# A change to a kernel

A Trainium2 kernel in raw Bass. Each change is traced through the code before it is run; then its result is given, and at the end why.

## The inputs

From the reference program:

~~~python
kernel_name = 'mk_xattn_seq_d2_seqx_r8_e5b3ff'
~~~

The reference program's inputs, by name, type and shape:

~~~text
x: float32 [8, 56, 256]
ctx_2048: float32 [8, 1500, 256]
mask_BxS2_bf1: bool [8, 1500]
L0_xattn_ln1_scale: float32 [256]
L0_xattn_ln1_offset: float32 [256]
L0_xattn_wq1: float32 [256, 2048]
L0_xattn_bq1: float32 [2048]
L0_xattn_wk1: float32 [256, 2048]
L0_xattn_bk1: float32 [2048]
L0_xattn_wv1: float32 [256, 2048]
L0_xattn_bv1: float32 [2048]
L0_xattn_wo1: float32 [2048, 256]
L0_xattn_bo1: float32 [256]
L0_xattn_bias_k1: float32 [1, 1, 16, 128]
L0_xattn_bias_v1: float32 [1, 1, 16, 128]
L0_xattn_ln2_scale: float32 [256]
L0_xattn_ln2_offset: float32 [256]
L0_xattn_wq2: float32 [256, 2048]
L0_xattn_bq2: float32 [2048]
L0_xattn_wk2: float32 [256, 2048]
L0_xattn_bk2: float32 [2048]
L0_xattn_wv2: float32 [256, 2048]
L0_xattn_bv2: float32 [2048]
L0_xattn_wo2: float32 [2048, 256]
L0_xattn_bo2: float32 [256]
L0_xattn_bias_k2: float32 [1, 1, 16, 128]
L0_xattn_bias_v2: float32 [1, 1, 16, 128]
L0_xattn_ln_mlp_scale: float32 [256]
L0_xattn_ln_mlp_offset: float32 [256]
L0_xattn_w_fc1: float32 [256, 1024]
L0_xattn_b_fc1: float32 [1024]
L0_xattn_w_fc2: float32 [1024, 256]
L0_xattn_b_fc2: float32 [256]
L1_xattn_Wq: float32 [256, 256]
L1_xattn_Wk: float32 [256, 256]
L1_xattn_Wv: float32 [256, 256]
L1_xattn_Wo: float32 [256, 256]
L1_xattn_ln_gamma: float32 [256]
L1_xattn_ln_beta: float32 [256]
L1_xattn_gate: float32 [1]
~~~

## The kernel

This version passes the check below. Parts that the changes do not touch are left out, as marked.

~~~python
from contextlib import ExitStack
import concourse.bass as bass
from concourse import mybir
ALU = mybir.AluOpType
ACT = mybir.ActivationFunctionType
F32 = mybir.dt.float32
F16 = mybir.dt.float16
BF16 = mybir.dt.bfloat16
U8 = mybir.dt.uint8
AX_X = mybir.AxisListType.X
B, Q, D, T, H, F = 8, 56, 256, 1500, 16, 1024
P = 128
DC = D // P
NQ = B * Q
R = H * Q
RT = R // P
# ... lines 17 to 19 left out
TILES = B * RT
QP = NQ // 4
NB = 3
CW = T // NB
TPB = NT // NB
# ... lines 25 to 52 left out
WINDOWS = [sorted({r // WR for r in (s * P, s * P + P - 1)}) for s in range(RT)]
# ... lines 54 to 71 left out
def build(nc, x_t, ctx_nat, ctx_t, ctx_p, mask, pack, vrows, gate, wq, wk, wv, wo, wkv2, wq2, wo2, w1, w2, scratch, out):
    es = ExitStack()
    with es:
        def sb(name, shape, dt=F32):
            return es.enter_context(nc.sbuf_tensor(name, shape, dt))
        def sem(name):
            return es.enter_context(nc.semaphore(name))
# ... lines 79 to 85 left out
        core = sb("core", [P, (VSLOTS + KSLOTS) * UNIT // 2 + probT_bytes // 4])
# ... lines 87 to 112 left out
        nmax = core[:, at:at + 2].rearrange("p (i n) -> p i n", i=2)
# ... lines 114 to 140 left out
        tokrow = rowbuf[:, 0:R].bitcast(F16).rearrange("p (i r) -> p i r", i=2)
# ... lines 142 to 148 left out
        one = sb("one", [P, 1], F16)
        epsc = sb("epsc", [P, 2])
        warm = sb("warm", [P, 1])
        mx3 = sb("mx3", [P, 2, 4])
# ... lines 153 to 176 left out
        SC = es.enter_context(nc.psum_tensor("SC", [P, 6 * 512], F32))
        S = [SC[:, i * 512:(i + 1) * 512] for i in range(NB)]
        TB = [SC[:, i * 512:(i + 1) * 512] for i in (3, 4)]
        M = SC[:, 5 * 512:6 * 512]
        PV = [es.enter_context(nc.psum_tensor(f"PV{i}", [P, 512], F32)) for i in range(2)]
        rs = S[0][:, 8:8 + NQ]
        VAR = [S[0], TB[0]]
# ... lines 184 to 233 left out
        h_ready = sem("h_ready")
        x_ready = sem("x_ready")
        q_mm = sem("q_mm")
        qp_mm = sem("qp_mm")
        qp_hi = sem("qp_hi")
        qp_lo = sem("qp_lo")
        tok_scores = sem("tok_scores")
        tok_ready = sem("tok_ready")
        tokrow_full = [sem(f"tokrow_full{k}") for k in range(2)]
        split_hi = sem("split_hi")
        m_mm = sem("m_mm")
        m_hi = sem("m_hi")
        m_lo = sem("m_lo")
        w_hi = sem("w_hi")
        w_lo = sem("w_lo")
        in_qo = sem("in_qo")
        aq_mm = sem("aq_mm")
        aq_hi = sem("aq_hi")
        aq_lo = sem("aq_lo")
        qbd_ready = sem("qbd_ready")
        mask_sum = sem("mask_sum")
# ... lines 255 to 260 stand in the diff
        pv_done = sem("pv_done")
        ph_hi = sem("ph_hi")
        ph_lo = sem("ph_lo")
        pth_full = [sem(f"pth_full{k}") for k in range(2)]
        ptl_full = [sem(f"ptl_full{k}") for k in range(2)]
        av_hi = sem("av_hi")
        av_lo = sem("av_lo")
        av_full = [sem(f"av_full{k}") for k in range(2)]
        rinv_ready = sem("rinv_ready")
        scale_ready = sem("scale_ready")
        ptok_done = sem("ptok_done")
        tok_turned = sem("tok_turned")
        tok_moved = sem("tok_moved")
        tok_out = sem("tok_out")
        tok_in = sem("tok_in")
        ptok_hi = sem("ptok_hi")
        ptok_pad = sem("ptok_pad")
        ptok_ready = sem("ptok_ready")
        tok_hi = sem("tok_hi")
        stats_done = sem("stats_done")
        ln_step = sem("ln_step")
        ln_step2 = sem("ln_step2")
# ... lines 283 to 294 left out
        q_lo = sem("q_lo")
# ... lines 296 to 307 left out
        W_Q, W_O = [], []
        for l in range(2):
# ... lines 310 to 313 left out
            W_O.append(len(chunks))
# ... lines 315 to 334 left out
        def slot_units(y):
            b, s = divmod(y, RT)
            return [NT * (b + 1) + j for j in SLOT_UNITS[s] if 0 <= y and NT * (b + 1) + j < NT * B]
        def at_slot(table, y):
            b, s = divmod(y, RT)
            if s not in table:
                return None
            back, w = table[s]
            return (b + back, w) if 0 <= b + back < B else None
        def unit_bank(n, y):
            if n < FIRST_MLP_UNIT:
                return (M, S[1], PV[0][:, :], PV[1][:, :])[n % 4]
            if n < PRE_UNITS:
                return (M, S[1])[n % 2]
            return (TB + [M])[n % NB]
        def unit_out(n, half):
            v, k = n % VSLOTS * UNIT, (VSLOTS + n % KSLOTS) * UNIT
            both = core16[:, v:v + 2 * (k - v)].rearrange("p (i n) -> p i n", i=2)[:, :, 0:UNIT]
            return both.rearrange("p i (h s d) -> p i h s d", h=H, s=2)[:, :, :, half, :]
        def unit_in(bank):
            return bank.rearrange("p (i h d) -> p i h d", i=2, h=H)
        def values(n, w):
            v = n % VSLOTS * UNIT
            return core16[:, v + w * P:v + (w + 1) * P]
        def scores_of(y):
            return SC[:, 0:T]
        def col(name, c):
            a = PACK[name] + c
            return pk[:, a:a + 1]
        SETS = ((S[0], S[1], S[2]), (TB[0], TB[1], M))
# ... lines 365 to 373 stand in the diff
        @block.sync
        def _(sp):
            def weights(lo, hi):
                for n in range(lo, hi):
                    if n >= 4:
                        sp.wait_ge(w_lo, 2 * (n - 3))
                    src = chunks[n][0]
                    sp.dma_start(wring[:, n % 4, 0:src.shape[1]], src).then_inc(w_full[n % 4], 16)
            def piece(l, b, k, natural):
                if l < 2:
                    n = 8 * (B * l + b) + (4 if natural else 0) + k
                    if n >= 4:
                        sp.wait_ge(stage_free, n - 3)
                    if B * l + b > B and not natural:
                        sp.wait_ge(stats_done, 4 * (b - 1) + k + 1)
                else:
                    sp.wait_ge(stage_free, 16 * B + 4 * b + k - 3)
                    if b == 0:
                        sp.wait_ge(stats_done, 4 * (B - 1) + k + 1)
                if natural:
                    src = ctx_nat[b, :, k * JP * D:(k + 1) * JP * D]
                    dst = stage[:, k, :]
                elif l == 2:
# ... lines 397 to 403 left out
            def token_row(l, b):
                g = B * l + b
                if g > 1:
                    sp.wait_ge(score_ready, 3 * RT * (g - 1))
                sp.wait_ge(tok_ready, l + 1)
                for n in range(4):
                    part, i = divmod(n, 2)
                    sp.dma_start(tokrow[n:n + 1, b % 2, :].rearrange("p (h q) -> p h q", h=H),
                                 tok_hl[part * H:(part + 1) * H, i, b * Q:(b + 1) * Q]).then_inc(tokrow_full[b % 2], 16)
            def mask_load(b):
                if b > 0:
                    sp.wait_ge(mask_ready, b)
                sp.dma_start(mask8[:, :], mask[b:b + 1, :].broadcast_to([P, T])).then_inc(mask_full, 16)
            def turn_high(t):
                i = t % 2
                sp.wait_ge(ph_hi, t + 1)
                if t >= 2:
                    sp.wait_ge(pv_done, t - 1)
                sp.dma_start_transpose(pT[:, i, 0:NT, :], ph[:, i, 0:TC]).then_inc(pth_full[i], 16)
            def turn_low(t):
                i = t % 2
                sp.wait_ge(ph_lo, t + 1)
                sp.dma_start_transpose(pT[:, i, NT:2 * NT, :], ph[:, i, TC:2 * TC]).then_inc(ptl_full[i], 16)
            def turn_average(t):
                g, s = divmod(t, RT)
                i = t % 2
                sp.wait_ge(av_lo, t + 1)
# ... lines 431 to 438 stand in the diff
                if s == 0 and 1 <= g and g + 1 < 2 * B + 1:
                    piece((g + 1) // B, (g + 1) % B, 3, False)
                if g == 2 * B - 1 and s == 3:
                    sp.wait_ge(pv_done, RT * g)
                    sp.dma_start(kvraw, wkv2.rearrange("p (c e) -> p c e", c=DC)).then_inc(in_kv, 16)
            def turn_keys(g):
                b, k = divmod(g, PIECES)
                sp.wait_ge(m_lo, 3 * g + 3)
                if b >= 2:
                    sp.wait_ge(as_score, RT * (b - 1))
                at = (VSLOTS + 3 * g % KSLOTS) * UNIT
                o = kst[:, b % 2, k * JP:(k + 1) * JP, :, :].rearrange("p j w t -> p (j w) t")
                sp.dma_start_transpose(o, core16[:, at:at + JP * UNIT]).then_inc(kt_full[g % 2], 16)
            def turn_audio(y):
                b, s = divmod(y, RT)
                i = y % 2
                sp.wait_ge(aph_hi, y + 1)
                if b > 0:
                    sp.wait_ge(apv_done, NW * (b - 1) + LAST_WINDOW[s] + 1)
                sp.dma_start_transpose(probT[:, 0:NT, s * P:(s + 1) * P], aph[:, i, 0:TC]).then_inc(apth_full[i], 16)
                sp.wait_ge(aph_lo, y + 1)
                sp.dma_start_transpose(probT[:, NT:2 * NT, s * P:(s + 1) * P], aph[:, i, TC:2 * TC])\
# ... lines 461 to 465 left out
                sp.wait_ge(tok_out, 16 * (l + 1))
                sp.wait_ge(ptok_pad, 1)
                for r in TOK_ROWS:
                    sp.dma_start(ptok[r:r + H, :].rearrange("p (b q) -> p b q", b=B),
                                 scratch.rearrange("(b h q) -> h b q", b=B, h=H)).then_inc(tok_in, 16)
            def attention(l):
                t0 = TILES * l
                token_row(l, 0)
                token_row(l, 1)
                for x in range(TILES + LAG + 1):
                    b, s = divmod(x, RT)
                    if 1 <= x <= TILES:
                        turn_high(t0 + x - 1)
                    if 1 <= x <= TILES:
                        turn_low(t0 + x - 1)
                    if x == TILES + LAG - 1:
                        token_probs_out(l)
                    if x == TILES + LAG:
                        token_probs_in(l)
                    if x > LAG:
                        turn_average(t0 + x - LAG - 1)
                    if x < TILES:
# ... lines 488 to 495 stand in the diff
            weights(0, 4)
            for k in range(PIECES):
                piece(0, 0, k, False)
            sp.dma_start(tg[:, 0:1], gate.broadcast_to([P, 1])).then_inc(in_gate, 16)
            weights(4, 8)
            for k in range(PIECES):
                piece(0, 0, k, True)
            for k in range(PIECES):
                piece(0, 1, k, False)
            attention(0)
            weights(W_O[0] + 4, W_O[0] + 8)
            weights(W_Q[1], W_Q[1] + 8)
            attention(1)
            piece(2, 1, 3, False)
            mask_load(0)
            sp.dma_start(wqa.rearrange("p c w e -> p (c w e)"), wq2).then_inc(in_qo, 16)
            sp.dma_start(woa.rearrange("p w e -> p (w e)"), wo2).then_inc(in_qo, 16)
            weights(W_O[1] + 4, len(chunks))
            for g in range(PIECES):
                turn_keys(g)
            for y in range(RT * B + 1):
                b, s = divmod(y, RT)
# ... lines 518 to 533 left out
        def _(pool):
# ... lines 535 to 540 left out
            nc.gpsimd.memset(one[:, :], 1.0)
# ... lines 542 to 580 left out
            def split(g, natural):
                l, b = divmod(g, B)
                par = g % 2
                if g >= 2:
                    if natural:
                        pool.wait_ge(pv_done, RT * (g - 1))
                    else:
                        pool.wait_ge(score_ready, 3 * RT * (g - 1))
                for k in range(PIECES):
# ... lines 590 to 592 left out
                    if natural:
                        src = stageN[:, k, :, :]
                        hi, lo = (nat[:, par, i, k * JP:(k + 1) * JP, :] for i in range(2))
                    else:
                        w = T * DC // PIECES
                        src = stageT[:, k, :]
                        hi, lo = (ctxT[:, par, i, k * w // T, (k * w) % T:(k * w) % T + w] for i in range(2))
# ... lines 600 to 609 left out
            def split_audio(b, k):
                if b == 0:
                    pool.wait_ge(score_ready, 3 * RT * (2 * B - 1))
# ... lines 613 to 615 left out
                if b >= 2:
                    between_tiles(RT * (b - 2) + 2 + k)
# ... lines 618 to 621 left out
            def spread_queries(b):
                if b >= 2:
                    pool.wait_ge(as_score, RT * (b - 1))
                rows = qbd[:, b % 2, :, :].rearrange("p s (w n) -> p s w n", w=NW)
                q = qhl[:, :, :, b * Q:(b + 1) * Q].rearrange("p w s q -> p s w q")
                for h in range(HW):
                    between_tiles(RT * (b - 1) + h // 2)
# ... lines 629 to 657 left out
        def _(pe):
            def mm(o, a, c, start, stop, skip=False):
                return nc.tensor.matmul(o, a, c, start=start, stop=stop, skip_group_check=skip)
            def layer_norm(n, fill):
                if n == 0:
                    pe.wait_ge(in_x, 16)
                for c in range(DC):
                    if n > 0:
                        pe.wait_ge(x_ready, DC * (n - 1) + c + 1)
                    ins = mm(S[2][:, 0:NQ], dmean[:, :], xT[:, c, :], c == 0, c == DC - 1)
# ... lines 668 to 671 left out
                for c in range(DC):
                    pe.wait_ge(sq_ready, DC * n + c + 1)
                    for j in range(NQ // QP):
                        ins = mm(VAR[c][0:QP, j:j + 1], sq[:, c, j * QP:(j + 1) * QP], dmean[:, 0:1], True, True)
# ... lines 676 to 680 left out
                for j in range(NQ // QP):
                    ins = mm(rs[:, j * QP:(j + 1) * QP], std[0:QP, 4 + j:5 + j].broadcast_to([QP, P]),
# ... lines 683 to 685 left out
            def keep_clock(count):
                for _ in range(count):
                    mm(TB[1][:, 0:P], dmean[:, :], dmean[:, :], True, True)
# ... lines 689 to 692 left out
            def mm3(o, a, c, start, stop):
                for n, (i, j) in enumerate(PASSES):
                    ins = mm(o, a(i), c(j), start and n == 0, stop and n == 2)
                return ins
            def first_product(o, n, chunk, width):
                for c in range(DC):
                    w = weights_in(chunk, c).rearrange("p s (c n) -> p s c n", c=DC)
                    pe.wait_ge(h_hi, DC * n + c + 1)
                    for i in range(2):
                        mm(o, w[:, i, c, 0:width], hT[:, 0, c, :], c == 0 and i == 0, False)
                for c in range(DC):
                    w = weights_in(chunk, c).rearrange("p s (c n) -> p s c n", c=DC)
                    pe.wait_ge(h_ready, DC * n + c + 1)
                    ins = mm(o, w[:, 0, c, 0:width], hT[:, 1, c, :], False, c == DC - 1)
                return ins
            def query_projection(l):
                def query(h):
                    if h == 0:
                        if l > 0:
                            pe.wait_ge(q_lo, H * l - 1)
                        first_product(TB[0][:, 0:NQ], l, W_Q[l], KD).then_inc(q_mm, 1)
                        return
                    if l > 0 or h >= 2:
                        pe.wait_ge(q_lo, H * l + h - 1)
                    j = h % HPC
                    for c in range(DC):
                        w = weights_in(W_Q[l] + h // HPC * 2, c).rearrange("p s (c n) -> p s c n", c=DC)
                        ins = mm3(TB[h % 2][:, 0:NQ], lambda i: w[:, i, c, j * KD:(j + 1) * KD],
                                  lambda i: hT[:, i, c, :], c == 0, c == DC - 1)
                    ins.then_inc(q_mm, 1)
                def through_keys(h):
                    w = weights_in(W_Q[l] + h // HPC * 2 + 1).rearrange("p s (j n) -> p s j n", j=HPC)
                    q = lambda i: hring[:, h % 4, i, :]
                    pe.wait_ge(q_lo, H * l + h + 1)
                    if h % 2 == 1 and h < H - 1:
                        token_score(h - 1)
# ... lines 729 to 735 stand in the diff
                def token_score(h):
                    if l == 0 and h == 0:
                        pe.wait_ge(const_ready, 4)
                    for i in range(2):
                        ins = mm(M[0:2 * H, 0:NQ], bkm[:, l, h, :, :].rearrange("p i g -> p (i g)"), hring[:, h % 4, i, :],
                                 h == 0 and i == 0, h == H - 1 and i == 1)
                    if h == H - 1:
                        ins.then_inc(tok_scores, 1)
                query(0)
                query(1)
# ... lines 746 to 766 stand in the diff
                    if x == 1 and c == 2:
                        pe.wait_ge(tok_ready, l + 1)
                    if t >= 2:
                        pe.wait_ge(exp_done, 3 * (t - 2) + c + 1)
                    bank = SETS[t % 2][c]
                    n = 0
                    for d in range(DC):
                        for qi, ci in PASSES:
# ... lines 775 to 790 stand in the diff
                if t >= 2:
                    pe.wait_ge(av_lo, t - 1)
                for j in range(NT):
                    w = width(j)
                    for ci in range(2):
                        mm(PV[i][:, 0:D], pT[0:w, i, j, :], nat[0:w, par, ci, j, :], j == 0 and ci == 0, False)
                pe.wait_ge(ptl_full[i], 16 * (t // 2 + 1))
                for j in range(NT):
                    w = width(j)
                    ins = mm(PV[i][:, 0:D], pT[0:w, i, NT + j, :], nat[0:w, par, 0, j, :], False, j == NT - 1)
                ins.then_inc(pv_done, 1)
            def attention(l):
                for x in range(1, TILES + LAG):
                    if x < TILES:
                        scores(l, x)
                    if x == TILES + LAG - 1:
                        head(l, 0)
                        pe.wait_ge(ptok_done, TILES * (l + 1))
                        nc.tensor.transpose(TB[0][0:TILES, 0:P], ptokc[:, :], ident[:, :]).then_inc(tok_turned, 1)
                        keep_clock(4)
                        for h in range(1, HEADS_IN_TAIL):
                            head(l, h)
                    if x >= LAG:
                        weigh(l, x - LAG)
            def unit(n, y):
                b, j = divmod(n, NT)
# ... lines 817 to 828 left out
                if n >= PRE_UNITS + NB:
                    pe.wait_ge(m_lo, n - 2)
                i = 0
                for d in range(DC):
                    for ai, wi in PASSES:
                        ins = mm(unit_bank(n, y), ctxA[:, ai, k, d, j % JP * P:(j % JP + 1) * P], wkv[:, wi, d, :],
# ... lines 835 to 837 left out
            def audio_scores(y):
                b, s = divmod(y, RT)
# ... lines 840 to 844 left out
                for c in range(NB):
# ... lines 846 to 851 left out
                    for w in WINDOWS[s]:
                        r0 = OFF[w] + s * P - BASE[w]
                        for i in range(2):
                            ins = mm(o, qbd[:, b % 2, i, r0:r0 + P], kst[:, b % 2, c * TPB:(c + 1) * TPB, w, :],
# ... lines 856 to 858 left out
            def audio_average(b, w):
                n = NW * b + w
                y = RT * b + FIRST_TILE[w]
# ... lines 862 to 865 left out
                for i in range(2):
                    for k in range(2):
                        pe.wait_ge((apth_full, aptl_full)[i][k], 16 * ((y + 2 - k) // 2))
                    for j in range(NT):
                        r = width(j)
                        ins = mm(PV[w % 2][:, 0:WR], values(NT * b + j, w)[0:r, :],
                                 probT[0:r, i * NT + j, w * WR:(w + 1) * WR], j == 0 and i == 0, j == NT - 1 and i == 1)
                ins.then_inc(apv_done, 1)
            def audio_attention():
                for y in range(RT * B + 3):
                    if y < RT * B:
# ... lines 877 to 883 left out
                    if y == RT * B:
                        for m in range(DC):
                            early_output(m)
            def early_output(m):
                pe.wait_ge(attn_ready, NW * (B - 1))
                for w in range(NW):
                    ins = mm(TB[m][:, 0:EARLY], woa[:, w, m * P:(m + 1) * P], attnT[:, w, 0:EARLY], w == 0, w == NW - 1)
                ins.then_inc(ew_mm, 1)
            def head(l, h):
                last = RT * (B - 1) + ((h + 1) * Q - 1) // P
# ... lines 894 to 901 left out
                for c in range(DC):
                    w = weights_in(W_O[l] + h // HPC * 2, c).rearrange("p s (c n) -> p s c n", c=DC)
                    mm3(o, lambda i: w[:, i, c, j * KD:(j + 1) * KD], lambda i: qs16[:, :, i, c, h * Q:(h + 1) * Q],
                        c == 0, False)
            def output_projection(l):
                def token_value(h):
# ... lines 908 to 910 left out
                    mm(head_bank(h)[:, 0:NQ], bvm[:, h, :], ptok16, False, True).then_inc(ah_mm, 1)
                def out(h):
                    w = weights_in(W_O[l] + h // HPC * 2 + 1).rearrange("p s (j n) -> p s j n", j=HPC)
# ... lines 914 to 916 left out
                    for c in range(DC):
                        ins = mm3(PV[c][:, 0:NQ], lambda i: w[:, i, h % HPC, c * P:(c + 1) * P],
# ... lines 919 to 925 left out
                for h in range(H):
# ... lines 927 to 931 left out
                    if l == 1 and h == 0:
# ... lines 933 to 935 left out
                        for c in range(DC):
                            ins = mm(TB[0], dmean[:, :], kvg[:, c, :], c == 0, c == DC - 1)
                        ins.then_inc(kv_mean, 1)
                    if l == 1 and h == H - 2:
                        pe.wait_ge(kv_centred, DC)
                        pe.wait_ge(wv2_ready, 1)
                        for w in range(NW):
                            for c in range(DC):
                                ins = mm(TB[0][:, w:w + 1], wv2[:, c, w * P:(w + 1) * P], col("beta", c), c == 0, c == DC - 1)
# ... lines 945 to 948 left out
            def mlp():
                def hidden(f):
# ... lines 951 to 954 left out
                    if f == 0:
                        first_product(TB[0][:, 0:NQ], 2, W_M, P).then_inc(f1_mm, 1)
                        return
                    for c in range(DC):
                        ins = mm3(TB[f % 2][:, 0:NQ], lambda i: w[:, i, c, j * P:(j + 1) * P],
                                  lambda i: hT[:, i, c, :], c == 0, c == DC - 1)
                    ins.then_inc(f1_mm, 1)
                def out(f):
# ... lines 963 to 966 left out
                    for c in range(DC):
                        ins = mm3(PV[c][:, 0:NQ], lambda i: w[:, i, f % 4, c * P:(c + 1) * P],
# ... lines 969 to 995 left out
            banks = PV + TB
            for w in range(NW):
                for c in range(DC):
                    pe.wait_ge(x_ready, 2 * DC + c + 1)
                    ins = mm(banks[w][:, 0:NQ], wqa[:, c, w, :], xT[:, c, :], c == 0, c == DC - 1)
                ins.then_inc(aq_mm, 1)
            audio_attention()
            pe.wait_ge(as_max, RT * B)
            for w in range(NW):
                pe.wait_ge(attn_ready, NW * (B - 1) + w + 1)
                for m in range(DC):
                    ins = mm((M, S[0])[m][:, 0:Q], woa[:, w, m * P:(m + 1) * P], attnT[:, w, EARLY:NQ], w == 0, w == NW - 1)
# ... lines 1008 to 1010 left out
        def _(act):
            def table(f):
                nc.scalar.activation(warm[:, :], epsc[:, 0:1], f)
            def layer_norm(n, fill=lambda at: None):
                if n == 0:
                    act.wait_ge(const_ready, 1)
                table(ACT.Sqrt)
# ... lines 1018 to 1026 left out
                    act.wait_ge(xn_ready, DC * n + c + 1)
                    nc.scalar.activation(hT[:, 0, c, :], xc[:, c, :], ACT.Identity,
                                         bias=col(f"ln_offset{n}", c)).then_inc(h_hi, 1)
                fill(2)
            def weights_high(i):
                n = i // 2
                act.wait_ge(w_full[n % 4], 16 * (n // 4 + 1))
                if n >= 4:
                    act.wait_ge(*chunks[n - 4][1])
                raw, hi, _ = split_of(i)
                nc.scalar.activation(hi, raw, ACT.Copy, scale=W_SCALE).then_inc(w_hi, 1)
            def query_projection(l):
                for h in range(H + 1):
                    if h < H:
                        act.wait_ge(q_mm, H * l + h + 1)
                        if h >= 4:
                            act.wait_ge(qp_mm, DC * (H * l + h - 3) + 1 - h % 2)
                        nc.scalar.activation(hring[:, h % 4, 0, :], TB[h % 2][:, 0:NQ], ACT.Identity,
                                             bias=col(("bq", l), h)).then_inc(q_hi, 1)
                    if h + 4 < 4 * WCH:
                        weights_high(2 * W_Q[l] + h + 4)
                    if h == H - 1:
# ... lines 1049 to 1054 stand in the diff
                            act.wait_ge(qp_mm, n + 1)
# ... lines 1056 to 1062 stand in the diff
                if c == 0:
                    act.wait_ge(negmax_ready, t + 1)
                    if t >= 2:
                        act.wait_ge(ptok_done, t - 1)
                nc.scalar.activation(prob[:, i, c * CW:c * CW + w], SETS[i][c][:, 0:w], ACT.Exp, bias=nmax[:, i, :],
                                     accum_out=sum3[:, i, c:c + 1]).then_inc(exp_done, 1)
            def probs_high(t):
                i = t % 2
                act.wait_ge(exp_done, 3 * t + 3)
                if t >= 2:
                    act.wait_ge(pth_full[i], 16 * (t // 2))
                nc.scalar.activation(ph[:, i, 0:T], prob[:, i, 0:T], ACT.Copy, scale=UP).then_inc(ph_hi, 1)
            def average_high(t):
                i = t % 2
                act.wait_ge(pv_done, t + 1)
                act.wait_ge(scale_ready, t + 1)
                if t >= 2:
                    act.wait_ge(av_full[i], 16 * (t // 2))
                nc.scalar.activation(av[:, i, 0:D], PV[i][:, 0:D], ACT.Copy, scale=rsc[:, t % 4, 1:2]).then_inc(av_hi, 1)
            def attention(l):
                for x in range(TILES + LAG + 1):
                    t = TILES * l + x
                    if x > LAG:
                        average_high(t - LAG - 1)
                    if x < TILES:
                        for c in range(NB):
                            exponentiate(l, t, c)
                        probs_high(t)
                    if x == TILES:
                        act.wait_ge(pth_full[0], 16 * (TILES // 2) * (l + 1))
                        act.wait_ge(ptl_full[0], 16 * (TILES // 2) * (l + 1))
                        for i in range(2):
                            weights_high(2 * W_O[l] + i)
                    if x == TILES + LAG - 1:
                        act.wait_ge(tok_turned, l + 1)
                        nc.scalar.activation(tokT, TB[0][0:TILES, 0:P], ACT.Copy).then_inc(tok_moved, 1)
                        table(ACT.Sqrt)
                        act.wait_ge(pth_full[1], 16 * (TILES // 2) * (l + 1))
                        act.wait_ge(ptl_full[1], 16 * (TILES // 2) * (l + 1))
                        for i in range(2, 6):
                            weights_high(2 * W_O[l] + i)
# ... lines 1104 to 1112 left out
            def audio_exponentiate(y):
                i = y % 2
                act.wait_ge(as_max, y + 1)
                nc.scalar.activation(prob[:, i, 0:T], prob[:, i, 0:T], ACT.Exp, scale=-1.0, bias=mx3[:, i, 0:1],
# ... lines 1117 to 1123 left out
            def pick_average(b, w):
                n = NW * b + w
                act.wait_ge(apv_done, n + 1)
                for h in range(HW):
                    own = slice(2 * KA * h, 2 * KA * (h + 1))
                    ins = nc.scalar.activation(attnT[own, w, b * Q:(b + 1) * Q], PV[w % 2][own, h * Q:(h + 1) * Q],
                                               ACT.Identity, scale=1.0 / PROB_SCALE, bias=vbias[own, w:w + 1])
                ins.then_inc(attn_ready, 1)
            def mask_row(b, par):
                act.wait_ge(mask_full, 16 * b + 16)
                nc.scalar.activation(maskb[:, par, :], mask8[:, :], ACT.Copy, accum_out=anym[:, 0:1])\
                    .then_inc(mask_sum, 1)
            def mask_addend(b, par):
                act.wait_ge(mask_term, 4 * b + 4)
                nc.scalar.activation(maskb[:, par, :], mask8[:, :], ACT.Identity, scale=-MASKED,
                                     bias=anym[:, 3:4]).then_inc(mask_ready, 1)
            def audio_attention():
                for y in range(RT * B + 4):
                    b, s = divmod(y, RT)
                    if 0 < y <= RT * B:
# ... lines 1144 to 1156 left out
            def output_projection(l):
                act.wait_ge(tok_in, 48 * (l + 1))
                nc.scalar.activation(ptok16, ptok, ACT.Copy, scale=TOK_SCALE).then_inc(ptok_hi, 1)
                for h in range(H):
# ... lines 1161 to 1173 left out
                    if l == 1 and h == H - 1:
                        act.wait_ge(vb_mm, 1)
                        nc.scalar.activation(vbias[:, :], TB[0][:, 0:NW], ACT.Copy, scale=0.5).then_inc(vb_ready, 1)
                    if h + 6 < 4 * WCH + 4:
                        weights_high(2 * W_O[l] + h + 6)
# ... lines 1179 to 1191 left out
            table(ACT.Gelu)
            for f in range(FC):
# ... lines 1194 to 1196 left out
                nc.scalar.activation(hid[:, f % 2, :], TB[f % 2][:, 0:NQ], ACT.Gelu, scale=1.0 / W_SCALE,
# ... lines 1198 to 1210 left out
            table(ACT.Exp)
            banks = PV + TB
# ... lines 1213 to 1217 left out
        def _(dve):
            def layer_norm(n, fill=lambda at: None):
                dve.wait_ge(mean_ready, n + 1)
                for c in range(DC):
                    ins = nc.vector.tensor_tensor(xc[:, c, :], xT[:, c, :], S[2][:, 0:NQ], ALU.subtract)
# ... lines 1223 to 1234 left out
                    nc.vector.scalar_tensor_tensor(xc[:, c, :], xc[:, c, :], col(f"ln_scale{n}", c), rs,
                                                   ALU.mult, ALU.mult).then_inc(xn_ready, 1)
                for c in range(DC):
                    dve.wait_ge(h_hi, DC * n + c + 1)
                    nc.vector.scalar_tensor_tensor(hT[:, 1, c, :], xc[:, c, :], col(f"ln_offset{n}", c),
                                                   hT[:, 0, c, :], ALU.add, ALU.subtract).then_inc(h_ready, 1)
                fill(2)
            def weights_low(i):
                dve.wait_ge(w_hi, i + 1)
                raw, hi, lo = split_of(i)
                nc.vector.scalar_tensor_tensor(lo, raw, W_SCALE, hi, ALU.mult, ALU.subtract).then_inc(w_lo, 1)
            def head_low(h, bank, ready, n, bias, done):
                dve.wait_ge(ready, n)
                nc.vector.scalar_tensor_tensor(hring[:, h % 4, 1, :], bank[:, 0:NQ], bias, hring[:, h % 4, 0, :],
                                               ALU.add, ALU.subtract).then_inc(done, 1)
            def query_projection(l):
                for h in range(H + 1):
                    if h < H:
                        head_low(h, TB[h % 2], q_hi, H * l + h + 1, col(("bq", l), h), q_lo)
                    if h + 4 < 4 * WCH:
                        weights_low(2 * W_Q[l] + h + 4)
                    if h == H - 1:
# ... lines 1257 to 1262 stand in the diff
                            dve.wait_ge(qp_hi, n + 1)
                            hi, lo = (qs16[:, :, i, c, (h - 1) * Q:h * Q] for i in range(2))
# ... lines 1265 to 1270 stand in the diff
                ins.then_inc(x_biased, 1)
            def average_low(t):
                i = t % 2
                dve.wait_ge(av_hi, t + 1)
                nc.vector.scalar_tensor_tensor(av[:, i, D:2 * D], PV[i][:, 0:D], rsc[:, t % 4, 1:2], av[:, i, 0:D],
                                               ALU.mult, ALU.subtract).then_inc(av_lo, 1)
            def ln_link(ins, n):
                ins.then_inc(ln_step, 1)
                dve.wait_ge(ln_step, n)
            def context_variance():
                dve.wait_ge(stats_done, 4 * B)
                st = stats[:, :, :, :].rearrange("p b j n -> p (b j) n")
                ln_link(nc.vector.tensor_tensor(stt[:, 1, :], st[:, :, 1], st[:, :, 4], ALU.subtract), 1)
                ln_link(nc.vector.tensor_tensor(stt[:, 0, :], st[:, :, 2], st[:, :, 5], ALU.add), 2)
                ln_link(nc.vector.scalar_tensor_tensor(stt[:, 1, :], stt[:, 1, :], D / 4.0, stt[:, 1, :],
                                                       ALU.mult, ALU.mult), 3)
                nc.vector.tensor_tensor(stt[:, 0, :], stt[:, 0, :], stt[:, 1, :], ALU.add).then_inc(ln_step2, 1)
                dve.wait_ge(ln_step2, 1)
                ln_link(nc.vector.tensor_scalar(stt[:, 0, :], stt[:, 0, :], 1.0 / D, None, ALU.mult), 4)
            def output_projection(l):
                dve.wait_ge(ptok_hi, l + 1)
                r = TOK_ROWS[2]
                nc.vector.scalar_tensor_tensor(ptok16[r:r + H, :], ptok[r:r + H, :], TOK_SCALE, ptok16[r:r + H, :],
                                               ALU.mult, ALU.subtract).then_inc(ptok_ready, 1)
                for h in range(H):
# ... lines 1296 to 1311 left out
                    if l == 1 and h in (2, 3):
                        c = h - 2
                        dve.wait_ge(kv_mean, 1)
                        nc.vector.tensor_tensor(kvg[:, c, :], kvg[:, c, :], TB[0], ALU.subtract).then_inc(kv_centred, 1)
# ... lines 1316 to 1320 left out
                    if h + 6 < 4 * WCH + 4:
                        weights_low(2 * W_O[l] + h + 6)
            def maximum(t, c):
                w = CW + 1 if c == NB - 1 else CW
                dve.wait_ge(score_ready, 3 * t + c + 1)
                nc.vector.tensor_reduce(mx3[:, t % 2, c:c + 1], SETS[t % 2][c][:, 0:w], AX_X, ALU.max)\
                    .then_inc(max_part, 1)
            def audio_minimum(y):
                b, i = y // RT, y % 2
                dve.wait_ge(as_score, y + 1)
                nc.vector.tensor_tensor_reduce(
                    out=prob[:, i, 0:T], in0=scores_of(y), in1=maskb[:, b % 2, :], scale=1.0, scalar=3.0e38,
                    op0=ALU.add, op1=ALU.min, accum_out=mx3[:, i, 0:1]).then_inc(as_max, 1)
# ... lines 1334 to 1346 left out
            def row_maximum(t):
                i = t % 2
                dve.wait_ge(max_part, 3 * t + 3)
                nc.vector.tensor_reduce(nmax[:, i, :], mx3[:, i, 0:NB], AX_X, ALU.max, negate=True)\
                    .then_inc(negmax_ready, 1)
            def total(t):
                dve.wait_ge(exp_done, 3 * t + 3)
                nc.vector.tensor_reduce(rsum[:, t % 2, 0:1], sum3[:, t % 2, 0:NB], AX_X, ALU.add).then_inc(sum_ready, 1)
# ... lines 1355 to 1374 left out
                    ins = nc.vector.scalar_tensor_tensor(lo[:, i, :, :], src[:, i, :, :], rstd[:, n:n + 1], hi[:, i, :, :],
                                                         ALU.mult, ALU.subtract)
                ins.then_inc(m_lo, 1)
            def context_stats(b, k):
                dve.wait_ge(stage_full[k], 16 * slot_uses(1, b, True))
                for j in range(JP):
                    ins = nc.vector.bn_stats(stats[:, b, k * JP + j, :], stageN[:, k, j, :])
                ins.then_inc(stats_done, 1)
            def mask_term_of(b):
                dve.wait_ge(mask_sum, b + 1)
                base = 4 * b
                nc.vector.tensor_scalar(anym[:, 1:2], anym[:, 0:1], 1.0, 1.0, ALU.min, ALU.subtract)\
                    .then_inc(mask_term, 1)
                dve.wait_ge(mask_term, base + 1)
                nc.vector.tensor_scalar(anym[:, 2:3], anym[:, 1:2], 3.0e38, 4.0, ALU.mult, ALU.mult)\
                    .then_inc(mask_term, 1)
                dve.wait_ge(mask_term, base + 2)
                nc.vector.tensor_scalar(anym[:, 1:2], anym[:, 2:3], 0.0, MASKED, ALU.mult, ALU.add)\
                    .then_inc(mask_term, 1)
                dve.wait_ge(mask_term, base + 3)
                nc.vector.tensor_copy(anym[:, 3:4], anym[:, 1:2]).then_inc(mask_term, 1)
            def attention(l):
# ... lines 1397 to 1403 stand in the diff
                        maximum(t, 2)
                        row_maximum(t)
                    if 1 <= x <= TILES:
                        total(t - 1)
                        probs_low(t - 1)
                        inverse(t - 1)
# ... lines 1410 to 1420 stand in the diff
                        bias_stream(f"bo{l}")
                    if x == LAG and l == 0:
                        r = TOK_ROWS[1]
                        dve.wait_ge(bd_step, 3)
                        nc.vector.tensor_tensor(bvd16[r:r + H, :, :], bvd[r:r + H, :, :], bvd16[r:r + H, :, :],
                                                ALU.subtract).then_inc(bvd_ready, 1)
                    if x > LAG:
                        average_low(t - LAG - 1)
                    if x < TILES and s >= 3 and B - 1 <= g < 2 * B - 1:
                        context_stats(g - B + 1, s - 3)
                    if x == TILES + LAG - 1:
                        for i in range(2, 6):
                            weights_low(2 * W_O[l] + i)
            def add_output(l):
                dve.wait_ge(x_biased, l + 1)
                for c in range(DC):
                    if c == 0:
                        dve.wait_ge(wo_half, l + 1)
                    else:
                        dve.wait_ge(wo_mm, H * (l + 1))
                    nc.vector.scalar_tensor_tensor(xT[:, c, :], PV[c][:, 0:NQ], W_SCALE ** -2, xT[:, c, :],
                                                   ALU.mult, ALU.add).then_inc(x_ready, 1)
# ... lines 1443 to 1448 left out
            def audio_attention():
                for y in range(RT * B + 1):
                    b, s = divmod(y, RT)
# ... lines 1452 to 1455 left out
                    if 0 < y <= RT * B:
                        audio_low(y - 1)
                    if y == RT * B:
                        add_audio(TB, ew_mm, 0, EARLY)
# ... lines 1460 to 1515 left out
            for c in range(DC):
# ... lines 1517 to 1520 left out
                nc.vector.scalar_tensor_tensor(xT[:, c, :], PV[c][:, 0:NQ], 1.0 / W_SCALE, xT[:, c, :],
                                               ALU.mult, ALU.add).then_inc(x_ready, 1)
            banks = PV + TB
# ... lines 1524 to 1533 left out
            add_audio((M, S[0]), aw_mm, EARLY, NQ)
# ... lines 1535 to 1592 left out
    args.update(wkv2=args.pop("aw_kv"), wq2=args.pop("aw_q"), wo2=args.pop("aw_o"))
# ... lines 1594 to 1597 left out
~~~

## The check

Each version is built for the chip and then run in the instruction-level simulator with its race detector on. The run must end, and the outputs must be finite and agree with the reference within bounds. A version can fail by a data race, a semaphore race, a deadlock, NaN or inf, wrong values, a read of memory that it has not written, or a refusal by the build. The simulator fills memory that was never written with NaN and refuses most reads of bytes that still belong to an earlier tile. The race detector takes semaphore waits and drains, with what follows from them, as order. Queue order serves between TensorE's matmuls and transposes, except in the row-tile case below; on another engine it does not order a compute instruction's write after an earlier compute instruction's read, whatever the distance. It also counts as data races, when nothing orders them, two engines on one PSUM bank and 32-partition quadrant, reads included; two matmuls from different row tiles of one tiling mode into one bank and quadrant; and two Pool instructions in which different Q7 cores both read or both write the same 16 partitions, the cores being counted from each operand's start partition. A wait on an engine's compute instruction covers its earlier compute instructions. Most reads of SBUF or PSUM bytes last written under another tensor's name are refused, padding included.

## Change 1, to the kernel above

~~~diff
--- before.py
+++ after.py
@@ -255,6 +255,8 @@
         mask_term = sem("mask_term")
         score_ready = sem("score_ready")
         max_part = sem("max_part")
+        early_scores = sem("early_scores")
+        token_max = sem("token_max")
         negmax_ready = sem("negmax_ready")
         exp_done = sem("exp_done")
         sum_ready = sem("sum_ready")
@@ -365,9 +367,7 @@
         def head_bank(h):
             return (S[0], S[1], S[2], TB[1], M)[h % (HEADS_AHEAD + 1)]
         def key_bank(h, c):
-            if h == H - 2:
-                return TB[c]
-            return PV[c] if h % 2 else S[c]
+            return PV[c] if h % 2 or h == H - 2 else S[c]
         def width(c):
             return LAST if c == NT - 1 else P
         block = es.enter_context(nc.Block())
@@ -431,8 +431,9 @@
                 o = qs16[:, g % B, :, :, s * P:(s + 1) * P].rearrange("p s c r -> p (s c) r")
                 sp.dma_start_transpose(o, av[:, i, :]).then_inc(av_full[i], 16)
             def loads(g, s):
-                if s in (1, 2) and g + 1 < 2 * B:
-                    for k in (2 * s - 2, 2 * s - 1):
+                first = 2 if g % B == 0 else 1
+                if s in (first, first + 1) and g + 1 < 2 * B:
+                    for k in (2 * (s - first), 2 * (s - first) + 1):
                         piece((g + 1) // B, (g + 1) % B, k, True)
                 if s >= 4 and g + 2 < 2 * B + 2:
                     piece((g + 2) // B, (g + 2) % B, s - 4, False)
@@ -488,8 +489,8 @@
                         loads(B * l + b, s)
                         if s == 0 and 1 <= b < B - 1:
                             token_row(l, b + 1)
-                        if x < 4:
-                            weights(W_O[l] + x, W_O[l] + x + 1)
+                        if 2 <= x < 6:
+                            weights(W_O[l] + x - 2, W_O[l] + x - 1)
             sp.dma_start(xT[:, :, :], x_t).then_inc(in_x, 16)
             sp.dma_start(pk[:, :], pack).then_inc(in_pack, 16)
             sp.dma_start(vr[:, :, :, :], vrows).then_inc(in_pack, 16)
@@ -729,7 +730,9 @@
                         token_score(h)
                     for c in range(DC):
                         n = DC * (H * l + h) + c
-                        if n >= 4:
+                        if h >= H - 2:
+                            pe.wait_ge(qp_lo, n - 1)
+                        elif n >= 4:
                             pe.wait_ge(qp_lo, n - 3)
                         ins = mm3(key_bank(h, c)[:, 0:NQ], lambda i: w[:, i, h % HPC, c * P:(c + 1) * P], q, True, True)
                         ins.then_inc(qp_mm, 1)
@@ -746,21 +749,23 @@
                 for h in range(H):
                     if h + 2 < H:
                         query(h + 2)
-                    if h >= H - 2:
-                        pe.wait_ge(qp_lo, DC * (H * l + H - 4) + h - (H - 2) + 1)
-                        scores(l, 0, h - (H - 2))
-                    if h == H - 2:
-                        pe.wait_ge(q_lo, H * (l + 1))
-                        token_score(h)
-                        token_score(h + 1)
-                    through_keys(h)
+                    if h < H - 2:
+                        through_keys(h)
+                pe.wait_ge(qp_lo, DC * (H * l + 3))
                 scores(l, 0, NB - 1)
+                pe.wait_ge(q_lo, H * (l + 1))
+                token_score(H - 2)
+                token_score(H - 1)
+                through_keys(H - 2)
+                for c in range(NB - 1):
+                    pe.wait_ge(qp_lo, DC * (H * l + H - 4) + c + 1)
+                    scores(l, 0, c)
+                through_keys(H - 1)
+                token_column(l, 0)
             def scores(l, x, only=None):
                 b, s = divmod(x, RT)
                 g, t = B * l + b, TILES * l + x
                 par = b % 2
-                if x == 1:
-                    pe.wait_ge(qp_lo, DC * H * (l + 1))
                 if s == 0:
                     pe.wait_ge(stage_free, 8 * g + 4)
                 for c in range(NB) if only is None else (only,):
@@ -775,16 +780,27 @@
                             ins = mm(bank[:, 0:CW], qs16[:, b, qi, d, s * P:(s + 1) * P],
                                      ctxT[:, par, ci, d, c * CW:(c + 1) * CW], n == 0, n == 3 * DC - 1)
                             n += 1
-                    if c == NB - 1:
-                        if s == 0:
-                            pe.wait_ge(tokrow_full[par], 256 * l + 32 * (b - par) + 64)
-                        ins = mm(bank[:, CW:CW + 1], tokrow[:, par, s * P:(s + 1) * P], one[:, :],
-                                 False, True, skip=True)
-                    ins.then_inc(score_ready, 1)
+                    if c < NB - 1:
+                        ins.then_inc(score_ready, 1)
+                    elif x == 0:
+                        ins.then_inc(early_scores, 1)
+                    else:
+                        token_column(l, x)
+            def token_column(l, x):
+                b, s = divmod(x, RT)
+                par = b % 2
+                bank = SETS[(TILES * l + x) % 2][NB - 1]
+                if s == 0:
+                    pe.wait_ge(tokrow_full[par], 256 * l + 32 * (b - par) + 64)
+                ins = mm(bank[:, CW:CW + 1], tokrow[:, par, s * P:(s + 1) * P], one[:, :],
+                         False, True, skip=True)
+                ins.then_inc(score_ready, 1)
             def weigh(l, x):
                 b, s = divmod(x, RT)
                 g, t = B * l + b, TILES * l + x
                 i, par = t % 2, b % 2
+                if x == 0:
+                    pe.wait_ge(qp_lo, DC * H * (l + 1))
                 if s == 0:
                     pe.wait_ge(stage_free, 8 * g + 8)
                 pe.wait_ge(pth_full[i], 16 * (t // 2 + 1))
@@ -1049,6 +1065,8 @@
                         act.wait_ge(tok_scores, l + 1)
                         nc.scalar.activation(tok_hl[:, 0, :], M[0:2 * H, 0:NQ], ACT.Copy, scale=QK_SCALE)\
                             .then_inc(tok_hi, 1)
+                    if h == H:
+                        table(ACT.Exp)
                     if h > 0:
                         for c in range(DC):
                             n = DC * (H * l + h - 1) + c
@@ -1056,7 +1074,6 @@
                             o = qs16[:, :, 0, c, (h - 1) * Q:h * Q]
                             nc.scalar.activation(o, key_bank(h - 1, c)[:, 0:NQ].rearrange("p (b q) -> p b q", b=B),
                                                  ACT.Copy, scale=QK_SCALE).then_inc(qp_hi, 1)
-                table(ACT.Exp)
             def exponentiate(l, t, c):
                 i = t % 2
                 w = CW + 1 if c == NB - 1 else CW
@@ -1257,6 +1274,8 @@
                         dve.wait_ge(tok_hi, l + 1)
                         nc.vector.scalar_tensor_tensor(tok_hl[:, 1, :], M[0:2 * H, 0:NQ], QK_SCALE, tok_hl[:, 0, :],
                                                        ALU.mult, ALU.subtract).then_inc(tok_ready, 1)
+                    if h == H:
+                        first_maximum(l)
                     if h > 0:
                         for c in range(DC):
                             n = DC * (H * l + h - 1) + c
@@ -1265,6 +1284,19 @@
                             nc.vector.scalar_tensor_tensor(
                                 lo, key_bank(h - 1, c)[:, 0:NQ].rearrange("p (b q) -> p b q", b=B), QK_SCALE, hi,
                                 ALU.mult, ALU.subtract).then_inc(qp_lo, 1)
+            def first_maximum(l):
+                t = TILES * l
+                dve.wait_ge(early_scores, l + 1)
+                nc.vector.tensor_reduce(mx3[:, 0, NB - 1:NB], SETS[0][NB - 1][:, 0:CW], AX_X, ALU.max).then_inc(max_part, 1)
+                for c in range(NB - 1):
+                    dve.wait_ge(score_ready, 3 * t + c + 1)
+                    nc.vector.tensor_reduce(mx3[:, 0, c:c + 1], SETS[0][c][:, 0:CW], AX_X, ALU.max).then_inc(max_part, 1)
+                dve.wait_ge(score_ready, 3 * t + NB)
+                nc.vector.tensor_copy(mx3[:, 0, NB:NB + 1], SETS[0][NB - 1][:, CW:CW + 1]).then_inc(token_max, 1)
+                dve.wait_ge(max_part, 3 * t + NB)
+                dve.wait_ge(token_max, l + 1)
+                nc.vector.tensor_reduce(nmax[:, 0, :], mx3[:, 0, 0:NB + 1], AX_X, ALU.max, negate=True)\
+                    .then_inc(negmax_ready, 1)
             def bias_stream(name):
                 for c in range(DC):
                     ins = nc.vector.tensor_scalar(xT[:, c, :], xT[:, c, :], col(name, c), None, ALU.add)
@@ -1397,7 +1429,7 @@
                 for x in range(TILES + LAG + 1):
                     b, s = divmod(x, RT)
                     g, t = B * l + b, TILES * l + x
-                    if x < TILES:
+                    if 0 < x < TILES:
                         maximum(t, 0)
                     if x in (1, TILES - 1):
                         maximum(t, 1)
@@ -1410,11 +1442,11 @@
                     if x == TILES:
                         for i in range(2):
                             weights_low(2 * W_O[l] + i)
-                    if x < TILES and x not in (1, TILES - 1):
+                    if 0 < x < TILES and x not in (1, TILES - 1):
                         maximum(t, 1)
                     if 1 <= x <= TILES:
                         scales(t - 1)
-                    if x < TILES and x not in (1, TILES - 1):
+                    if 0 < x < TILES and x not in (1, TILES - 1):
                         maximum(t, 2)
                         row_maximum(t)
                     if x == LAG + 1:
~~~

### Trace

1. Hunks in order.
- Semaphores `early_scores` and `token_max` are added.
- `key_bank`: head 14 moves from `TB[c]` to `PV[c]`.
- `loads`: natural pieces move to s = 2, 3 when `g % B == 0`.
- SP `attention`: `W_O` weight loads move from x = 0..3 to x = 2..5.
- `through_keys`: the wait becomes `qp_lo >= n - 1` for h >= 14.
- Tail of PE `query_projection` is reordered: chunk 2 of tile 0, token scores, keys 14, chunks 0 and 1, keys 15, `token_column(l, 0)`.
- `scores` loses the `x == 1` wait on `qp_lo`; `token_column` is split out; `weigh` gains the wait at x = 0.
- ACT `table(ACT.Exp)` moves to h == H.
- DVE gains `first_maximum(l)` at h == H, before the low split of head 15; `attention` skips the maxima at x = 0.

2. Constants. H = 16, DC = 2, R = 896, RT = 7, TILES = 56, CW = 500, NQ = 448. `SETS[0]` = S0, S1, S2; `SETS[1]` = TB0, TB1, M. For l = 0, n = 2h + c and the split of (h, c) brings `qp_lo` to n + 1. Tile s reads `qs16` columns 128s to 128s+127; head h owns columns 56h to 56h+55.

3. `key_bank`. Head 13 uses PV (n = 26, 27), 14 uses PV (28, 29), 15 uses PV (30, 31). Waits `n - 1`: 27, 28 for head 14 (head 13's low reads done), 29, 30 for head 15 (head 14's). DVE's low follows ACT's high through `qp_hi`, so both readers are finished before each overwrite.

4. Chunk 2 of tile 0, bank S2. It reads columns 0..127, heads 0..2, needing `qp_lo >= 6`; the wait is `DC * 3` = 6. S2 is no key bank; its last reader is the layer-norm subtract, ordered through `h_ready`. Chunks 0 and 1 wait for `qp_lo` 25 and 26, the lows of head 12 in S0 and S1. The banks are free.

5. Removed wait at x == 1. Tile 1 reads columns 128..255, heads 2..4, long done. It writes TB0, TB1: last readers are the query splits, covered by `q_lo >= 16`; M is covered by `tok_ready` at `x == 1 and c == 2`. Tile 6 reads columns 768..895, heads 13..15, needing `qp_lo >= 32`. `weigh(l, 0)` waits for 32 at x = LAG; LAG's value is left out. Also tile 2 waits for `exp_done`, and exponentiation of tile 0 follows ACT's highs, but the low of head 15 comes on DVE before `maximum(1, 0)`, so tile 3's `exp_done` wait for tile 1 implies `negmax_ready` 2, whose instruction covers the earlier `qp_lo` 32. Tile 6 is ordered whatever LAG is. `weigh` writes PV only after 32.

6. `token_column(l, 0)`: do the written-bits of S2 survive? Chunk 2's first matmul has `start=True` and clears the whole bank; column 500 is then clear, and the `start=False` matmul overwrites it. Matmuls in between target M, PV, S0, S1, none S2. The value is right.

7. `score_ready` counts. Tile 0 now increments in the order c0, c1, token column: 1, 2, 3. `early_scores` takes chunk 2. DVE waits 1, 2, 3 match. Three increments per tile remain, so `3 * RT * (g - 1)` waits hold. For l = 1, t = 56: waits 169, 170, 171, and `max_part` reaches 168 + 3 = 171, equal to `3 * t + NB`. 56 is even, so `SETS[0]` and slot 0 are right.

8. Deadlock in the tail? `token_column` waits for `tokrow_full[0] >= 64`; SP's `token_row` waits for `tok_ready`, raised by DVE at h == 15, which needs `tok_hi`, ACT at h == 15, which needs `tok_scores`. PE raises that after `q_lo >= 16` (DVE `head_low` at h = 15, first in that trip) and after chunk 2. DVE at h = 15 earlier needs `qp_mm` up to head 13, issued in the loop. Then DVE h = 15 splits head 14 (`qp_lo` 29, 30), PE runs keys 15 and the token column, DVE enters `first_maximum`. PE needs nothing from DVE past 30 before `score_ready` 3. ACT's wait at h = 15, `qp_mm >= 2*12 + 0` = 24, is met in the loop. Chunk 2 also waits `stage_free >= 8g + 4`, independent of the tail. No cycle.

9. Bank S2 between engines in `first_maximum`. The lines:
- DVE: `dve.wait_ge(early_scores, l + 1)`, then `tensor_reduce(mx3[:, 0, 2:3], S2[:, 0:CW])`, all 128 partitions.
- PE: `token_column(l, 0)` writes `S2[:, CW:CW + 1]`, all 128 partitions (tokrow slice is 128 wide), same bank.
Is there an order between them? PE's waits before the token column: `qp_lo >= 30` and `tokrow_full`, which follows `tok_ready`. All those DVE increments are issued at h <= 15, before `first_maximum` at h = 16. So the DVE read is not ordered before the PE write. In the other direction, the read waits only on `early_scores`; DVE's other knowledge of PE comes through `qp_hi` 30, that is `qp_mm` 30 (keys 14), which precedes the token column. The wait on `score_ready >= 3` comes after the reduce. The columns differ (0..499 against 500), but the Trainium skill, "PSUM — Partial Sum Buffer", states that a TensorE write and a VectorE read on one bank and quadrant collide even at disjoint columns, and the check counts it as a race. Neither access is ordered with the other: a PSUM bank conflict on S2, in layer 0, on every schedule.

10. `mx3` in `first_maximum`. The shape is [P, 2, 4]; columns 2, 0, 1, 3 are all written before the reduce over 0:4, ordered by `max_part` and `token_max`. The earlier reader of slot 0 (row maximum of tile 54, for l = 1) is covered through long chains of waits. `nmax` slot 0 is read by tile 54's exponentiation, which precedes ACT's later work that DVE waits on. Operands are fp32 with one PSUM input; legal.

11. ACT reading S2 for tile 0 waits `negmax_ready` 1, after the token column and all DVE reads. Ordered. `table(ACT.Exp)` writes `warm` again; previous write is `table(ACT.Sqrt)`, and ACT's own later increments were waited on by PE and returned through `q_mm`, so it is covered.

12. SP shifts. At g = 0, natural pieces of g = 1 load at s = 2, 3 rather than 1, 2, before the s >= 4 pieces; the order of pieces is unchanged, so `stage_free` counts hold. Weights at x = 2..5 are consumed by ACT from x == TILES; their `w_lo` waits concern query chunks already split. Both only delay loads.

13. Weighing. Counts, banks for the key products, and the removed wait all close. One fault is found: step 9, the unordered DVE read of S2 columns 0..499 against the PE token-column write to S2 column 500. It has no ordering edge on any schedule and arises at the end of the first query projection, before any output. The build has nothing new to refuse beyond two more semaphores. The forecast is a data race reported as a PSUM bank conflict.

Verdict before the run: it fails with a data race (chance of passing: 7 in 100).

### Result

The version failed with a data race.

~~~text
PsumBankConflict: PSUM bank conflict (core 0): PE WRITE(SC) and the earlier DVE READ(SC) both use PSUM bank 2, partitions 0-31, and nothing orders them: the earlier instruction is DVE instruction #73 and engine PE is only synchronized with DVE instructions through #72.
Prior Instruction I-16254 : DVE TensorReduce wait:S[early_scores]>=1 out=[dt.float32@mx3_set+2:[[8, 128], [1, 1]]] in=[dt.float32@SC_set+1024:[[3072, 128], [1, 500]]] op=AluOpType.max axis=AxisListType.X  update:S[max_part]++1
Current Instruction I-3027 :  PE Matmult wait:S[tokrow_full0]>=64 out=[dt.float32@SC_set+1524:[[3072, 128], [1, 1]]] in=[dt.float16@one_set:[[1, 128], [1, 1]], dt.float16@rowbuf_set:[[3584, 128], [1, 128]]] start_tensor_calc=False stop_tensor_calc=True tile_size=(128, 128) tile_position=(0, 0)  update:S[score_ready]++1
~~~

## Trying a fix

Step 9 found it: DVE #73, the early reduce over `S2` columns 0 to 499, against the PE write of column 500 in bank 2. PE is synchronized with DVE only through #72. The repair makes `token_column(l, 0)` wait for that reduce's own `max_part` increment, number `3 * TILES * l + 1`.

~~~diff
--- before.py
+++ after.py
@@ -762,4 +762,5 @@
                     scores(l, 0, c)
                 through_keys(H - 1)
+                pe.wait_ge(max_part, 3 * TILES * l + 1)
                 token_column(l, 0)
             def scores(l, x, only=None):
~~~

The wait puts the column write after the early reduce, while chunk 2 is still reduced early. Counts 1 and 169 follow 0 and 168 earlier maxima. The reduce needs only chunk 2 and the splits of head 14, all supplied before the wait, so no cycle forms. `score_ready` 3 still guards the later copy. The remaining risk is a fault hidden behind this one, perhaps in the moved loads or in left-out lines; the recounted banks and counts make that unlikely. Chance of passing: 88 in 100.

The patched version passed the check.

The run confirms that one wait orders the pair in both layers and that the rest of the change passes with it; the patched version was not run on a chip. The patch cures the fault. It gives up the overlap of the early reduce with the token column and with the PE work queued behind it. Dropping the early reduce and reading `S2` after `score_ready` reaches 3 would also order them, but would lose part of the change.

## Why change 1 failed

The rule that decides the case comes from the message and from the Trainium skill, "PSUM — Partial Sum Buffer": two engines on one bank and 32-partition quadrant collide even at disjoint columns. In the passing kernel `score_ready` was raised by the token matmul, so `maximum(t, 2)` read the bank after it. A chip would be harmed whenever the two overlap: the same page gives a `PSUM_COLLISION` error and wrong reads (not run).

The trace in hindsight. The forecast before the run was right, and step 9 decided it. One phrase in that step, "on every schedule", holds for the missing order, while an overlap on a chip depends on timing. Step 5 lacked LAG's value but closed without it, through `exp_done` 4 and `negmax_ready` 2. Step 8 took the `stage_free` wait as independent, though its increments stand in left-out lines. Steps 4 and 12 also leaned on left-out lines. Step 12 speaks of g = 0 alone, though `g % B == 0` moves the loads at g = 8 as well, where the order of pieces is likewise unchanged. The patched version passes with only one wait added, which settles for the simulator the doubts of steps 3 to 8 and 10 to 12.

To carry over. When a change lets VectorE or ScalarE read part of a PSUM bank on an early semaphore while a later matmul still writes other columns of that bank, check that waits order the read and the write, directly or through a chain; disjoint columns in the same bank and quadrant do not separate them.
